# A change to a kernel

A Trainium2 kernel in raw Bass. Each change is traced through the code before it is run; then its result is given, and at the end why.

## The inputs

From the reference program:

~~~python
kernel_name = 'mk_early_fusion_d4_tok_img1024_r4_436ead'
~~~

The reference program's inputs, by name, type and shape:

~~~text
x: float32 [4, 1, 512, 256]
txt: float32 [4, 32, 256]
L0_tok_W_qkv: float32 [256, 768]
L0_tok_b_qkv: float32 [768]
L0_tok_W_out: float32 [256, 256]
L0_tok_b_out: float32 [256]
L0_tok_ln_gamma: float32 [256]
L0_tok_ln_beta: float32 [256]
L0_attn_Wqkv: float32 [768, 256]
L0_attn_Wout: float32 [256, 256]
L0_attn_alpha: float32 [16, 8]
L0_attn_beta: float32 [16, 8]
L0_ffn_t_emb: float32 [4, 256]
L0_ffn_sw1: float32 [256, 512]
L0_ffn_sb1: float32 [512]
L0_ffn_sw3: float32 [256, 512]
L0_ffn_sb3: float32 [512]
L0_ffn_sw2: float32 [512, 256]
L0_ffn_sb2: float32 [256]
L0_ffn_w1: float32 [8, 256, 256]
L0_ffn_b1: float32 [8, 256]
L0_ffn_w2: float32 [8, 256, 256]
L0_ffn_b2: float32 [8, 256]
L1_attn_Wq: float32 [256, 256]
L1_attn_Wk: float32 [256, 256]
L1_attn_Wv: float32 [256, 256]
L1_attn_Wo: float32 [256, 256]
L1_ffn_enc_w: float32 [256, 512]
L1_ffn_enc_b: float32 [512]
L1_ffn_s2c_w: float32 [512, 64]
L1_ffn_s2c_b: float32 [64]
L1_ffn_r_w1: float32 [64, 64]
L1_ffn_r_b1: float32 [64]
L1_ffn_r_w2: float32 [64, 8]
L1_ffn_r_b2: float32 [8]
L1_ffn_e_w1: float32 [8, 64, 256]
L1_ffn_e_b1: float32 [8, 256]
L1_ffn_e_w2: float32 [8, 256, 64]
L1_ffn_e_b2: float32 [8, 64]
L1_ffn_c2s_w: float32 [64, 512]
L1_ffn_c2s_b: float32 [512]
L1_ffn_dec_w: float32 [512, 256]
L1_ffn_dec_b: float32 [256]
L1_ffn_ln_g: float32 [256]
L1_ffn_ln_b: float32 [256]
L2_attn_Wq: float32 [256, 1024]
L2_attn_Wk: float32 [256, 1024]
L2_attn_Wv: float32 [256, 1024]
L2_attn_Wr: float32 [1024, 256]
L2_ffn_ln1_g: float32 [256]
L2_ffn_ln1_b: float32 [256]
L2_ffn_Wqkv: float32 [256, 768]
L2_ffn_bqkv: float32 [768]
L2_ffn_Wo: float32 [256, 256]
L2_ffn_bo: float32 [256]
L2_ffn_ln2_g: float32 [256]
L2_ffn_ln2_b: float32 [256]
L2_ffn_gate_w: float32 [256, 8]
L2_ffn_W1: float32 [8, 256, 1024]
L2_ffn_b1: float32 [8, 1024]
L2_ffn_W2: float32 [8, 1024, 256]
L2_ffn_b2: float32 [8, 256]
L2_ffn_rW1: float32 [256, 1024]
L2_ffn_rb1: float32 [1024]
L2_ffn_rW2: float32 [1024, 256]
L2_ffn_rb2: float32 [256]
L2_ffn_coef_w: float32 [256, 2]
L2_ffn_coef_b: float32 [2]
L3_attn_ln_g: float32 [256]
L3_attn_ln_b: float32 [256]
L3_attn_w_qkv: float32 [768, 256]
L3_attn_b_qkv: float32 [768]
L3_attn_w_ent: float32 [1, 256]
L3_attn_b_ent: float32 [1]
L3_attn_w_out: float32 [256, 256]
L3_attn_b_out: float32 [256]
L3_ffn_w12: float32 [8, 1024, 256]
L3_ffn_w3: float32 [8, 256, 512]
L3_ffn_gate_w: float32 [8, 256]
~~~

## The kernel

This version passes the check below. Parts that the changes do not touch are left out, as marked.

~~~python
import concourse.bass as bass
from concourse import mybir
from contextlib import ExitStack, contextmanager
F32 = mybir.dt.float32
BF16 = mybir.dt.bfloat16
F32R = mybir.dt.float32r
ALU = mybir.AluOpType
ACT = mybir.ActivationFunctionType
AX = mybir.AxisListType
P = 128
B = 4
S_IMG, S_TXT = 512, 32
T = S_IMG + S_TXT
D = 256
KC = D // P
# ... lines 16 to 18 left out
E = 8
# ... lines 20 to 40 left out
STACKS = {"k": (K_PARTS, PART_ROWS), "q": (Q_PARTS, P), "b": (BIAS_PARTS, P)}
# ... lines 42 to 54 left out
def stage(nc, label):
    numbers = []
    with ExitStack() as scope:
        def sb(name, shape, dt):
            return scope.enter_context(nc.sbuf_tensor(f"{label}_{name}", shape, dt))
        def sem(name):
            s = scope.enter_context(nc.semaphore(f"{label}_{name}"))
            numbers.append(s.num)
            return s
# ... lines 64 to 66 left out
class Chain:
    def __init__(self, eng, sem):
        self.eng, self.sem, self.n = eng, sem, 0
    def __call__(self, ins):
        self.n += 1
        ins.then_inc(self.sem, 1)
        self.eng.wait_ge(self.sem, self.n)
def layer_norm(nc, env, label, src, dst, n, eps, gamma=None, beta=None, add_to=None,
               prefetch=()):
# ... lines 76 to 78 left out
    with stage(nc, label) as (block, sb, sem):
# ... lines 80 to 83 left out
        if prefetch:
            @block.sync
            def _(sp):
                for to, of in prefetch:
                    sp.dma_start(to, of).then_inc(prefetched, 16)
                sp.wait_ge(prefetched, 16 * len(prefetch))
# ... lines 90 to 105 left out
        def _(act):
            act.preload_act_table_set("natural_log_exp_and_others")
            for i, (a, b) in enumerate(pieces):
                act.wait_ge(centered, i + 1)
                act.activation(square[:, :, a:b], dst[:, :, a:b], ACT.Square).then_inc(squared, 1)
# ... lines 111 to 140 left out
def attention_order(wide, poly, bias, heads, nch, parts):
# ... lines 142 to 156 left out
        before = None
# ... lines 158 to 173 left out
    else:
        sides = "kqb" if bias else "kq"
        steps += [("dense", side, 0) for side in sides]
        first = ahead(0)
# ... lines 178 to 180 left out
        before, norm = None, None
# ... lines 182 to 209 left out
def attention(nc, env, label, x, n, wqkv, out, causal=False, poly=False, bias=False, wide=False,
# ... lines 211 to 220 left out
    cut = 256 if causal and not wide else n // 2
# ... lines 222 to 239 left out
    with stage(nc, label) as (block, sb, sem):
        sides = () if wide else ("kqb" if bias else "kq")
        high = {s: sb(f"high_{s}", [P, KC, n], F32R) for s in sides}
        low = {s: sb(f"low_{s}", [P, KC, n], F32R) for s in sides}
# ... lines 244 to 260 left out
        pool_step, dve_step = sem("pool_step"), sem("dve_step")
# ... lines 262 to 277 left out
        def mask_into(pe, use, pieces, t, mask):
            lo = toks[t][1]
            first = toks[t][0] + lo
# ... lines 281 to 287 left out
        if prefetch:
            @block.sync
            def _(sp):
                for dst, src in prefetch:
                    sp.dma_start(dst, src).then_inc(prefetched, 16)
                sp.wait_ge(prefetched, 16 * len(prefetch))
        @block.tensor
        def _(pe):
            for step in steps:
# ... lines 297 to 311 left out
                elif kind == "value":
                    _, t, w, _ = step
                    a = toks[t][0]
                    width = 512 if wide else D + (1 if gate else 0)
# ... lines 316 to 429 left out
        def _(act):
            for step in steps:
# ... lines 432 to 444 left out
                elif kind == "stack":
                    _, side, g, h, _ = step
                    if wide:
# ... lines 448 to 450 left out
                        dst, done = (kst, k_high) if side == "k" else (qst, q_high)
                        act.activation(two(dst[g % 2][:, h, :]), both(use, 0, P, n // 2), ACT.Copy).then_inc(done, 1)
# ... lines 453 to 457 left out
                elif kind == "prob":
# ... lines 459 to 466 left out
                    dst = prob[lo:P, (block_no % 2) * heads + h, :]
# ... lines 468 to 479 left out
                elif kind == "ocopy":
# ... lines 481 to 499 left out
                    if cut * 2 == n:
                        act.activation(two(osum[:, g % 2, :]), ps[:, k:k + 2, 0:cut], ACT.Copy).then_inc(sums_copied, 1)
# ... lines 502 to 505 left out
                elif kind == "mrow":
# ... lines 507 to 510 left out
                    src = ps[:, b0:b0 + k, :].bitcast(BF16)
                    act.activation(qst2[g % 2][MAX_ROW:MAX_ROW + 3, h:h + k, :],
                                   src[MAX_ROW:MAX_ROW + 3, :, 0:n], ACT.Copy).then_inc(mrows_ready, 1)
# ... lines 514 to 574 left out
        def _(dve):
            chain = Chain(dve, dve_step)
            for no, step in enumerate(steps):
# ... lines 578 to 580 left out
                if kind == "dense":
                    _, side, mc, _ = step
                    dve.wait_ge(high_ready[side], mc + 1)
                    dve.scalar_tensor_tensor(out=two(low[side][:, mc, :]), in0=both(use, 0, P, n // 2),
                                             scalar=vec({"q": bq, "k": bk, "b": "zero"}[side], mc),
                                             in1=two(high[side][:, mc, :].bitcast(F32)), op0=ALU.add,
                                             op1=ALU.subtract).then_inc(low_ready[side], 1)
                elif kind == "value":
# ... lines 589 to 592 left out
                    src = ps[lo:P, bank(use, 0), 0:nh * hd].rearrange("p (h d) -> p h d", h=nh)
                    dst = value[lo:P, t, w * nh:(w + 1) * nh, 0:hd]
# ... lines 595 to 602 left out
                    if gate:
# ... lines 604 to 606 left out
                        dve.tensor_scalar(dst, dst, gates[lo:P, t:t + 1], None, ALU.mult).then_inc(values_ready, 1)
                elif kind == "stack" and wide:
                    _, side, g, h, _ = step
                    if side == "k":
                        dve.wait_ge(k_high, g + 1)
                        dve.tensor_tensor(two(kst2[g % 2][0:hd, h, :]), both(use, 0, hd, n // 2),
                                          two(kst[g % 2][0:hd, h, :].bitcast(F32)), ALU.subtract).then_inc(k_stacked, 1)
                    else:
                        dve.wait_ge(q_high, g + 1)
                        dve.tensor_tensor(two(qst[g % 2][hd:P, h, :]), both(use, hd, P, n // 2),
                                          two(qst[g % 2][hd:P, h, :].bitcast(F32)), ALU.subtract).then_inc(q_stacked, 1)
# ... lines 618 to 645 left out
def out_projection(nc, env, label, o, n, wo, res, dst, bo="zero", factor=None, parts=4):
    ps, vec = env["ps"], env["vec"]
    pieces = [(0, n // 2), (n // 2, n)]
    with stage(nc, label) as (block, sb, sem):
# ... lines 650 to 660 left out
        def _(dve):
            chain = Chain(dve, step)
            for mc in range(KC):
                dve.wait_ge(projected, mc + 1)
                src = ps[:, 2 * mc:2 * mc + 2, 0:n // 2]
# ... lines 666 to 669 left out
                else:
                    chain(dve.tensor_scalar(scaled[:, :, :], src, vec(bo, mc), factor, ALU.add, ALU.mult))
                    chain(dve.tensor_tensor(d, r, scaled[:, :, :], ALU.add))
def hash_ffn(nc, env, label, x, h, w):
    ps, vec = env["ps"], env["vec"]
    fc, n = 4, T
    half, per = n // 2, n // E
    slots = 4
    pieces = [(0, half), (half, n)]
    steps = [(k, f) for f in range(fc) for k in "ab"] + [("c", mc) for mc in range(KC)]
    for e in range(E):
# ... lines 681 to 683 left out
    steps.append(("d", E - 1))
    def mine(t, c, e):
        lo, hi = sorted((3 * e % E, (3 * e + 3) % E))
        return t[:, c, :].rearrange("p (j r) -> p r j", r=E)[:, lo:hi + 1:hi - lo, :]
    with stage(nc, label) as (block, sb, sem):
        w1 = sb("w1", [P, E, KC, D], F32)
        w2 = sb("w2", [P, E, KC, D], F32)
        gated = sb("gated", [P, fc, n], F32)
        silu = sb("silu", [P, fc, n], F32)
        hidden = sb("hidden", [P, 2, KC, 2 * per], F32)
# ... lines 694 to 696 left out
        w1_loaded = [sem(f"w1_loaded{e}") for e in range(E)]
        w2_loaded = [sem(f"w2_loaded{e}") for e in range(E)]
        silu_ready, gated_ready, hidden_ready, step = map(sem, ("silu_ready", "gated_ready", "hidden_ready", "step"))
        @block.sync
        def _(sp):
            for e in range(E):
                sp.dma_start(w1[:, e, :, :], w["f0_w1"][e].rearrange("(c p) n -> p c n", p=P)).then_inc(w1_loaded[e], 16)
                sp.dma_start(w2[:, e, :, :], w["f0_w2"][e].rearrange("(c p) n -> p c n", p=P)).then_inc(w2_loaded[e], 16)
        @block.tensor
        def _(pe):
            for use, (kind, k) in enumerate(steps):
# ... lines 708 to 710 left out
                if kind in "ab":
                    m = w["f0_sw1"] if kind == "a" else w["f0_sw3"]
                    for i, (a, b) in enumerate(pieces):
                        for c in range(KC):
                            mm = pe.matmul(ps[:, 2 * s + i, 0:half], m[:, c, k * P:k * P + P], x[:, c, a:b],
                                           start=(c == 0), stop=(c == KC - 1))
                elif kind == "c":
                    pe.wait_ge(gated_ready, fc)
                    for i, (a, b) in enumerate(pieces):
                        for f in range(fc):
                            mm = pe.matmul(ps[:, 2 * s + i, 0:half], w["f0_sw2"][:, f, k * P:k * P + P],
                                           gated[:, f, a:b], start=(f == 0), stop=(f == fc - 1))
                elif kind == "u":
                    pe.wait_ge(w1_loaded[k], 16)
                    for f in range(KC):
                        for c in range(KC):
                            mm = pe.matmul(ps[:, 2 * s + f, 0:2 * per].rearrange("p (r j) -> p r j", r=2),
                                           w1[:, k, c, f * P:f * P + P], mine(x, c, k),
                                           start=(c == 0), stop=(c == KC - 1))
                else:
                    pe.wait_ge(w2_loaded[k], 16)
                    pe.wait_ge(hidden_ready, k + 1)
                    for mc in range(KC):
                        for f in range(KC):
                            mm = pe.matmul(ps[:, 2 * s + mc, 0:2 * per], w2[:, k, f, mc * P:mc * P + P],
                                           hidden[:, k % 2, f, :], start=(f == 0), stop=(f == KC - 1))
                mm.then_inc(filled[s], 1)
        @block.scalar
        def _(act):
            for use, (kind, k) in enumerate(steps):
                s = use % slots
                if kind == "a":
                    act.wait_ge(filled[s], use // slots + 1)
                    act.activation(silu[:, k, :].rearrange("p (i w) -> p i w", i=2), ps[:, 2 * s:2 * s + 2, 0:half],
                                   ACT.Silu, bias=vec("f0_sb1", k)).then_inc(silu_ready, 1)
                    act.wait_ge(silu_ready, k + 1)
                    act.sem_inc(freed[s], 1)
                elif kind == "u":
# ... lines 749 to 752 left out
                    for f in range(KC):
                        a = act.activation(hidden[:, k % 2, f, :], ps[:, 2 * s + f, 0:2 * per], ACT.Gelu,
# ... lines 755 to 759 left out
        def _(dve):
            chain = Chain(dve, step)
            for use, (kind, k) in enumerate(steps):
                s = use % slots
                src = ps[:, 2 * s:2 * s + 2, 0:half]
                if kind == "b":
                    dve.wait_ge(filled[s], use // slots + 1)
                    dve.wait_ge(silu_ready, k + 1)
                    dve.scalar_tensor_tensor(out=gated[:, k, :].rearrange("p (i w) -> p i w", i=2), in0=src,
# ... lines 769 to 773 left out
                elif kind == "c":
                    dve.wait_ge(filled[s], use // slots + 1)
                    chain(dve.tensor_scalar(tmp[:, :].rearrange("p (i w) -> p i w", i=2), src, vec("f0_sb2", k), 0.5,
# ... lines 777 to 779 left out
                elif kind == "d":
                    dve.wait_ge(filled[s], use // slots + 1)
                    for mc in range(KC):
# ... lines 783 to 787 left out
def dense_layers(nc, env, label, layers):
    ps, vec = env["ps"], env["vec"]
# ... lines 790 to 792 left out
    with stage(nc, label) as (block, sb, sem):
# ... lines 794 to 796 left out
        def _(pe):
            for use, (li, mc) in enumerate(steps):
                src, rows, weight, m, _, _, _, _ = layers[li]
                s = use % slots
                if mc == 0 and use:
                    pe.wait_ge(evacuated, use)
                elif use >= slots:
                    pe.wait_ge(evacuated, use - slots + 1)
                kcs = src.shape[1]
                for i in range(2):
                    for k in range(kcs):
                        mm = pe.matmul(ps[0:m, 2 * s + i, 0:half], weight[0:rows, k, mc * P:mc * P + m],
                                       src[0:rows, k, i * half:(i + 1) * half], start=(k == 0), stop=(k == kcs - 1))
                mm.then_inc(filled[s], 1)
        @block.scalar
        def _(act):
            for use, (li, mc) in enumerate(steps):
                _, _, _, m, _, dst, func, b = layers[li]
                s = use % slots
                act.wait_ge(filled[s], use // slots + 1)
# ... lines 817 to 823 stand in the diff
    slots = 2
    toks = chunks(T)
    nt = len(toks)
    ne = E + (1 if dense_expert else 0)
    xk = x.shape[1]
    rk = route_x.shape[1]
    rw = E + (2 if dense_expert else 0)
# ... lines 831 to 837 stand in the diff
            if e == 0 and f == early:
                steps += [("turn", 0, 0), ("spread", 0, 0)]
            if e and f == 0:
                steps.append(("spread", e, 0))
            steps.append(("up", e, f))
            if gated:
                steps.append(("up2", e, f))
    if early == hidden_chunks:
        at = 1 + early
        steps[at:at] = [("turn", 0, 0), ("spread", 0, 0)]
    routed = steps.index(("spread", 0, 0))
    hid_bufs = 4
    split = xrows == P
    lag = 2 if split else 1
    with stage(nc, label) as (block, sb, sem):
        logits = sb("logits", [P, nt, rw], F32)
        names = ("left", "chosen", "first", "key", "weight", "pick1")
        left, chosen, first, key, weight, pick1 = [sb(k, [P, nt, E], F32) for k in names]
        top1, top2, mk, total, inv = [sb(k, [P, nt, 1], F32) for k in ("top1", "top2", "mk", "total", "inv")]
        cmax, csum, cinv = [sb(k, [P, nt, 1], F32) for k in ("cmax", "csum", "cinv")]
        coef = sb("coef", [P, nt, 2], F32)
# ... lines 859 to 865 stand in the diff
        if split:
            x_parts = [sb(f"x_{k}", [P, xk, T], F32R) for k in ("high", "low")]
            w1_parts = [sb(f"w1_{k}", [P, 2, xk, width], F32R) for k in ("high", "low")]
# ... lines 869 to 875 stand in the diff
        route_loaded, b2_loaded, prefetched = sem("route_loaded"), sem("b2_loaded"), sem("prefetched")
        w1_loaded = [sem(f"w1_loaded{i}") for i in range(2)]
        w2_loaded = [sem(f"w2_loaded{i}") for i in range(2)]
        chain_sem, logits_ready, exp_ready, diff_ready, comb_ready, comb_t_ready = map(
            sem, ("chain", "logits_ready", "exp_ready", "diff_ready", "comb_ready", "comb_t_ready"))
        cleared, spread_ready, act_ready, hidden_ready, expert_up, down_done, acc_ready, out_step = map(
# ... lines 882 to 896 stand in the diff
                if e == 2:
                    for dst, src in prefetch:
                        sp.dma_start(dst, src).then_inc(prefetched, 16)
                if e >= 2 and split:
# ... lines 901 to 907 stand in the diff
                    sp.wait_ge(w2_split, e)
                sp.dma_start(w2b[:, e % w2_bufs, :, :], w2[e].rearrange("(c p) n -> p c n", p=P))\
                    .then_inc(w2_loaded[e % 2], 16)
            if prefetch:
                sp.wait_ge(prefetched, 16 * len(prefetch))
        def last_read(use):
            kind, e, f = steps[use]
            no = e * hidden_chunks + f
            return {"logit": (logits_read, 1), "turn": (comb_t_ready, 2), "spread": (spread_ready, e + 1),
                    "up": (act_ready, no + 1), "up2": (product_ready, no + 1)}[kind]
# ... lines 918 to 936 stand in the diff
        def _(pe):
            def down(e, f):
                pe.wait_ge(hidden_ready, e * hidden_chunks + f + 1)
                if f == 0 and split:
                    pe.wait_ge(w2_split, e + 1)
                elif f == 0:
                    pe.wait_ge(w2_loaded[e % 2], 16 * (e // 2 + 1))
                no = e * hidden_chunks + f
                last = no == ne * hidden_chunks - 1 and b2 is None
                for mc in range(mcs):
                    for i in range(2):
                        if split:
                            for j, (w, hid) in enumerate(products(w2_parts, hidden_parts)):
                                mm = pe.matmul(acc(mc, i), w[:, e % 2, f, mc * P:mc * P + om],
                                               hid[:, no % hid_bufs, i * half:(i + 1) * half],
                                               start=(no == 0 and j == 0), stop=(last and j == 2))
                            continue
                        mm = pe.matmul(acc(mc, i), w2b[:, e % 2, f, mc * P:mc * P + om],
                                       hidden[:, no % hid_bufs, i * half:(i + 1) * half], start=(no == 0), stop=last)
                mm.then_inc(down_done, 1)
            pending = []
            for use, (kind, e, f) in enumerate(steps):
                s = use % slots
# ... lines 960 to 966 stand in the diff
                                           w_route[0:route_rows, k, :], start=(k == 0), stop=(k == rk - 1),
                                           skip_group_check=True)
                elif kind == "turn":
                    pe.wait_ge(comb_ready, 1)
                    for t, (a, rows) in enumerate(toks):
                        i = a // BANK
                        mm = pe.transpose(ps[0:9, 2 * s + i, a - i * BANK:a - i * BANK + rows], comb[0:rows, t, :],
                                          c32("ident")[0:rows, 0:rows])
                elif kind == "spread":
                    if e == 0:
                        pe.wait_ge(comb_t_ready, 2)
                    for i in range(2):
                        mm = pe.matmul(ps[:, 2 * s + i, 0:half], c32("pick")[0:9, e * P:e * P + P],
                                       comb_t[:, i * half:(i + 1) * half], start=True, stop=True)
                else:
                    if f == 0 and kind == "up" and split:
                        pe.wait_ge(*((w1_split, e) if e else (w1_first_split, 1)))
                        if e == 0:
                            pe.wait_ge(x_split, 1)
                    elif f == 0 and kind == "up":
                        pe.wait_ge(w1_loaded[e % 2], 16 * (e // 2 + 1))
                    off = (hidden_chunks * P if kind == "up2" else 0) + f * P
                    for i in range(2):
                        for k in range(xk):
                            if split:
                                for j, (w, xp) in enumerate(products(w1_parts, x_parts)):
                                    mm = pe.matmul(ps[:, 2 * s + i, 0:half], w[:, e % 2, k, off:off + P],
                                                   xp[:, k, i * half:(i + 1) * half], start=(k == 0 and j == 0),
                                                   stop=(k == xk - 1 and j == 2))
                                continue
                            mm = pe.matmul(ps[:, 2 * s + i, 0:half], w1b[0:xrows, e % 2, k, off:off + P],
                                           x[0:xrows, k, i * half:(i + 1) * half], start=(k == 0), stop=(k == xk - 1))
                mm.then_inc(filled[s], 1)
                if kind == ("up2" if gated else "up"):
                    pending.append((e, f))
                    while len(pending) > lag and use > routed:
                        down(*pending.pop(0))
            while pending:
                down(*pending.pop(0))
            if b2 is not None:
                pe.wait_ge(b2_loaded, 16)
                for mc in range(mcs):
                    for i in range(2):
                        mm = pe.matmul(acc(mc, i), b2_rows[0:ne, mc * P:mc * P + om],
                                       comb_t[0:ne, i * half:(i + 1) * half], start=False, stop=True)
                mm.then_inc(acc_ready, 1)
            else:
                pe.wait_ge(down_done, ne * hidden_chunks)
                pe.sem_inc(acc_ready, 1)
        @block.scalar
        def _(act):
            def high_part(no):
                act.wait_ge(weighted, no + 1)
                if no >= hid_bufs:
# ... lines 1021 to 1031 stand in the diff
                a = act.activation(coef[:, :, :], coef[:, :, :], ACT.Exp)
            a.then_inc(exp_ready, 1)
            for use, (kind, e, f) in enumerate(steps):
                s = use % slots
                no = e * hidden_chunks + f
                src = ps[:, 2 * s:2 * s + 2, 0:half]
                if kind == "turn":
                    act.wait_ge(filled[s], use // slots + 1)
                    act.activation(comb_t[:, 0:BANK], ps[0:9, 2 * s, :], ACT.Copy).then_inc(comb_t_ready, 1)
                    act.activation(comb_t[:, BANK:T], ps[0:9, 2 * s + 1, 0:T - BANK], ACT.Copy).then_inc(comb_t_ready, 1)
                elif kind == "spread":
                    act.wait_ge(filled[s], use // slots + 1)
                    if e >= 2:
                        act.wait_ge(hidden_ready, (e - 1) * hidden_chunks)
                    act.activation(spread[:, e % 2, :].rearrange("p (i w) -> p i w", i=2), src, ACT.Copy)\
                        .then_inc(spread_ready, 1)
                elif kind == "up":
                    act.wait_ge(filled[s], use // slots + 1)
                    if no >= hid_bufs and split:
                        act.wait_ge(hidden_ready, no - hid_bufs + 1)
                    elif no >= hid_bufs:
                        act.wait_ge(down_done, no - hid_bufs + 1)
                    dst = (gate_act if gated else hidden)[:, no % hid_bufs, :]
                    args = {} if b1 is None else {"bias": vec(b1, no)}
                    act.activation(dst.rearrange("p (i w) -> p i w", i=2), src, func, **args).then_inc(act_ready, 1)
                    if split:
# ... lines 1058 to 1063 stand in the diff
        def _(dve):
            chain = Chain(dve, chain_sem)
            def low_part(no):
                dve.wait_ge(high_ready, no + 1)
                b = no % hid_bufs
                dve.tensor_tensor(hidden_parts[1][:, b, :], hidden[:, b, :], hidden_parts[0][:, b, :].bitcast(F32),
                                  ALU.subtract).then_inc(hidden_ready, 1)
            def over_experts(t):
                return t[:, :, 0:1].to_broadcast([P, nt, E])
            chain(dve.memset(logits[:, :, :], 0.0))
            chain(dve.memset(comb[:, :, :], 0.0))
            dve.wait_ge(filled[0], 1)
            for t, (a, rows) in enumerate(toks):
                chain(dve.tensor_copy(logits[0:rows, t, :], ps[0:rows, 0, 16 * t:16 * t + rw]))
            dve.sem_inc(logits_read, 1)
            if route_b:
                bias_row = row(route_b)
                nb = 2 if dense_expert else E
                off = E if dense_expert else 0
                for t in range(nt):
                    chain(dve.tensor_tensor(logits[:, t, off:off + nb], logits[:, t, off:off + nb], bias_row, ALU.add))
            lg = logits[:, :, 0:E]
            chain(dve.tensor_reduce(top1[:, :, :], lg, op=ALU.max, axis=AX.X))
            chain(dve.tensor_tensor(left[:, :, :], lg, over_experts(top1), ALU.subtract))
            if dense_expert:
                lc = logits[:, :, E:E + 2]
                chain(dve.tensor_reduce(cmax[:, :, :], lc, op=ALU.max, axis=AX.X))
                chain(dve.tensor_tensor(coef[:, :, :], lc, cmax[:, :, 0:1].to_broadcast([P, nt, 2]), ALU.subtract))
            dve.sem_inc(diff_ready, 1)
            if split:
                dve.wait_ge(x_high_ready, 1)
                dve.tensor_tensor(x_parts[1][:, :, :], x[:, :, :], x_parts[0][:, :, :].bitcast(F32), ALU.subtract)\
                    .then_inc(x_split, 1)
                dve.wait_ge(w1_high_ready, 1)
                dve.tensor_tensor(w1_parts[1][:, 0, :, :], w1b[:, 0, :, :], w1_parts[0][:, 0, :, :].bitcast(F32),
                                  ALU.subtract).then_inc(w1_first_split, 1)
            def pick_first(dst, of, best):
# ... lines 1101 to 1104 left out
                chain(dve.tensor_tensor(dst, key[:, :, :], over_experts(mk), ALU.is_equal))
            pick_first(pick1[:, :, :], lg, top1)
            if top == 2:
# ... lines 1108 to 1110 left out
                pick_first(first[:, :, :], chosen[:, :, :], top2)
                chain(dve.tensor_tensor(pick1[:, :, :], pick1[:, :, :], first[:, :, :], ALU.add))
            dve.wait_ge(exp_ready, 1)
            if top == 2:
# ... lines 1115 to 1117 left out
                chain(dve.tensor_tensor(comb[:, :, 0:E], weight[:, :, :], over_experts(inv), ALU.mult))
            else:
# ... lines 1120 to 1125 left out
                chain(dve.tensor_tensor(comb[:, :, 0:E], pick1[:, :, :], over_experts(inv), ALU.mult))
                chain(dve.tensor_copy(comb[:, :, E:E + 1], coef[:, :, 1:2]))
            dve.sem_inc(comb_ready, 1)
            for use, (kind, e, f) in enumerate(steps):
                s = use % slots
                no = e * hidden_chunks + f
                if kind != ("up2" if gated else "up"):
                    continue
                buf = hidden[:, no % hid_bufs, :]
                weights = spread[:, e % 2, :]
                dve.wait_ge(act_ready, no + 1)
                if gated:
                    g = gate_act[:, no % hid_bufs, :]
                    dve.wait_ge(filled[s], use // slots + 1)
                    if no >= hid_bufs and not split:
                        dve.wait_ge(down_done, no - hid_bufs + 1)
                    dve.tensor_tensor(buf.rearrange("p (i w) -> p i w", i=2), ps[:, 2 * s:2 * s + 2, 0:half],
                                      g.rearrange("p (i w) -> p i w", i=2), ALU.mult).then_inc(product_ready, 1)
                    dve.wait_ge(product_ready, no + 1)
                if f == 0:
                    dve.wait_ge(spread_ready, e + 1)
                if not split:
                    dve.tensor_tensor(buf, buf, weights, ALU.mult).then_inc(hidden_ready, 1)
                    continue
                dve.tensor_tensor(buf, buf, weights, ALU.mult).then_inc(weighted, 1)
                if no:
                    low_part(no - 1)
            if split:
                low_part(ne * hidden_chunks - 1)
            dve.wait_ge(acc_ready, 1)
            for mc in range(mcs):
                src = ps[0:om, 4 + 2 * mc:6 + 2 * mc, 0:half]
                finish(dve, chain, mc, src)
def build(nc, a):
# ... lines 1160 to 1163 left out
    with ExitStack() as scope:
        def sb(name, shape, dt=F32):
            return scope.enter_context(nc.sbuf_tensor(name, shape, dt))
        ps = scope.enter_context(nc.psum_tensor("banks", [P, 8, BANK], F32))
        vectors, rows = sb("vectors", [P, vec_n]), sb("rows", [P, row_n])
        consts, consts16 = sb("consts", [P, c_n]), sb("consts16", [P, c16_n], BF16)
        h, xa, xb = sb("h", [P, KC, T]), sb("xa", [P, KC, T]), sb("xb", [P, KC, T])
        ab = sb("alpha_beta_sb", [24, D])
        wqkv = [sb(f"wqkv{k}", [P, KC, 3 * D + 1]) for k in range(2)]
        wo = [sb(f"wo{k}", [P, 4, D]) for k in range(2)]
        place = {"tok": 0, "a0": 1, "a1": 0, "a2": 1, "a3": 0}
# ... lines 1175 to 1185 left out
        def weights(label):
            k = place[label]
            width = a[f"{label}_qkv"].shape[-1]
            return [(wqkv[k][:, :, 0:width], a[f"{label}_qkv"]), (wo[k][:, :, :], a[f"{label}_o"])]
        env = {"ps": ps, "vec": vec, "row": row, "c": c, "c16": c16, "pick_parts": pick_parts, "alpha_beta": ab}
        with stage(nc, "load") as (block, sb2, sem):
            loads = [(vectors[:, :], a["vectors"]), (rows[:, :], a["rows"]), (consts[:, :], a["consts"]),
                     (consts16[:, :], a["consts16"]), (ab[:, :], a["alpha_beta"])]
            loads += weights("tok")
            raw = {k: sb2(f"raw_{k}", [P, 2, 8, w], F32) for k, (_, w) in STACKS.items()}
            loaded, stacks_loaded = sem("loaded"), sem("stacks_loaded")
            rounded = sem("rounded")
            @block.sync
            def _(sp):
                for k, t in raw.items():
                    sp.dma_start(t[:, :, :, :], a[f"stack_{k}"]).then_inc(stacks_loaded, 16)
                for dst, src in loads:
                    sp.dma_start(dst, src).then_inc(loaded, 16)
                sp.wait_ge(loaded, 16 * len(loads))
            @block.vector
            def _(dve):
                dve.wait_ge(stacks_loaded, 16 * len(raw))
                for k, t in raw.items():
                    dve.tensor_copy(stacks[k][:, :, :, :], t[:, :, :, :]).then_inc(rounded, 1)
        with nc.Fori(0, B) as b:
            with stage(nc, "input") as (block, _, sem):
                loaded = sem("loaded")
                @block.sync
                def _(sp):
                    sp.dma_start(h[:, :, 0:S_IMG], a["x"][b]).then_inc(loaded, 16)
                    sp.dma_start(h[:, :, S_IMG:T], a["txt"][b]).then_inc(loaded, 16)
                    sp.wait_ge(loaded, 32)
            def small_attention(label, x, n, res, dst, bo="zero", factor=None, gamma=None, **kw):
                o = scope2.enter_context(nc.sbuf_tensor(f"{label}_o", [P, 4, n], F32))
                k = place[label]
                attention(nc, env, label, x, n, wqkv[k], o, **kw)
                out_projection(nc, env, f"{label}_out", o, n, wo[k], res, dst, bo=bo, factor=factor)
            with ExitStack() as scope2:
                small_attention("tok", h, S_IMG, h, h, bo="tok_bo", bq="tok_bq", bk="tok_bk", bv="tok_bv",
                                exp_scale=HD ** -0.5, prefetch=weights("a0"))
            layer_norm(nc, env, "ln_tok", h, h, S_IMG, "eps5", "tok_g", "tok_b")
            layer_norm(nc, env, "ln_a0", h, xa, T, "eps5")
            with ExitStack() as scope2:
                small_attention("a0", xa, T, h, h, causal=True, bias=True, exp_scale=HD ** -0.5,
                                prefetch=weights("a1"))
            with ExitStack() as scope2:
                f0 = {k: scope2.enter_context(nc.sbuf_tensor(f"{k}_sb", list(a[k].shape), F32))
                      for k in ("f0_sw1", "f0_sw3", "f0_sw2")}
                layer_norm(nc, env, "ln_f0", h, xa, T, "eps5",
                           prefetch=[(t[:, :, :], a[k]) for k, t in f0.items()])
                hash_ffn(nc, env, "f0", xa, h, {**f0, "f0_w1": a["f0_w1"], "f0_w2": a["f0_w2"]})
            layer_norm(nc, env, "ln_a1", h, xa, T, "eps5")
            with ExitStack() as scope2:
                small_attention("a1", xa, T, h, h, causal=True, poly=True, exp_scale=HD ** -0.5,
                                prefetch=weights("a2"))
            with ExitStack() as scope2:
                def sb2(name, shape):
                    return scope2.enter_context(nc.sbuf_tensor(name, shape, F32))
                f1 = {k: sb2(f"{k}_sb", list(a[k].shape)) for k in
                      ("f1_enc_w", "f1_s2c_w", "f1_r_w1", "f1_c2s_w", "f1_dec_w")}
                spikes = sb2("spikes", [P, 4, T])
                cont, rh, moe_out = sb2("cont", [64, 1, T]), sb2("rh", [64, 1, T]), sb2("moe_out", [64, 1, T])
                layer_norm(nc, env, "ln_f1", h, xa, T, "eps5",
                           prefetch=[(t[:, :, :], a[k]) for k, t in f1.items()])
                dense_layers(nc, env, "f1_in", [
                    (xa, P, f1["f1_enc_w"], P, 4, spikes, ACT.Sigmoid, "f1_enc"),
                    (spikes, P, f1["f1_s2c_w"], 64, 1, cont, ACT.Identity, "f1_s2c"),
                    (cont, 64, f1["f1_r_w1"], 64, 1, rh, ACT.Relu, "f1_rb1")])
                def keep(dve, chain, mc, src):
                    chain(dve.tensor_copy(moe_out[:, 0, :].rearrange("p (i w) -> p i w", i=2), src))
                moe(nc, env, "m1", cont, 64, rh, 64, a["f1_r_w2"], "f1_rb2", 2, a["f1_e_w1"], a["f1_e_w2"], 2, 64,
                    ACT.Relu, b1="f1_eb1", b2=a["f1_e_b2"], finish=keep)
# ... lines 1258 to 1270 stand in the diff
            layer_norm(nc, env, "ln_a2x", h, xa, T, "eps5")
            layer_norm(nc, env, "ln_a2", xa, xb, T, "eps5", "a2_g1", "a2_b1")
# ... lines 1273 to 1297 stand in the diff
                def _(sp):
                    sp.dma_start(a["out"][b], h[:, :, :]).then_inc(stored, 16)
                    sp.wait_ge(stored, 16)
def kernel(**inputs):
    import ml_dtypes
    import numpy as np
    import concourse.bacc as bacc
    from concourse.bass_utils import run_bass_kernel_spmd
    i = {k: np.asarray(v) for k, v in inputs.items()}
    f32 = np.float32
    def halves(w, p=P):
        return np.ascontiguousarray(w.reshape(-1, p, w.shape[-1]).transpose(1, 0, 2))
    def by_partition(v, p=P):
        v = v.reshape(-1, p).T
        return np.concatenate([v, np.zeros((P - p, v.shape[1]), f32)]) if p < P else v
    def head_rows(w):
        out = np.zeros((4, VW, 4, w.shape[-1]), f32)
        out[:, :HD] = w.reshape(4, 4, HD, -1).transpose(1, 2, 0, 3)
        return out.reshape(P, 4, -1)
    def twice(w):
        return np.repeat(w.reshape(D, NH, 1, HD2), 2, 2).reshape(D, -1)
    tok_w = i["L0_tok_W_qkv"].reshape(D, NH, 3, HD).transpose(0, 2, 1, 3).reshape(D, 3 * D)
    tok_b = i["L0_tok_b_qkv"].reshape(NH, 3, HD).transpose(1, 0, 2).reshape(3, D)
    a2_b = i["L2_ffn_bqkv"].reshape(3, D)
    a3_b = i["L3_attn_b_qkv"].reshape(3, D)
    vectors = {
        "zero": np.zeros((P, 4), f32), "eps5": np.full((P, 1), 1e-5, f32), "eps6": np.full((P, 1), 1e-6, f32),
# ... lines 1325 to 1333 left out
        "f1_g": by_partition(i["L1_ffn_ln_g"]), "f1_b": by_partition(i["L1_ffn_ln_b"]),
        "a2_g1": by_partition(i["L2_ffn_ln1_g"]), "a2_b1": by_partition(i["L2_ffn_ln1_b"]),
        "a2_bq": by_partition(a2_b[0]), "a2_bk": by_partition(a2_b[1]), "a2_bo": by_partition(i["L2_ffn_bo"]),
        "a2_g2": by_partition(i["L2_ffn_ln2_g"]), "a2_b2": by_partition(i["L2_ffn_ln2_b"]),
        "f2_b1": np.concatenate([by_partition(i["L2_ffn_b1"]), by_partition(i["L2_ffn_rb1"])], 1),
# ... lines 1339 to 1341 left out
    rows = {"tok_bv": tok_b[2], "a2_bv": a2_b[2], "a3_bv": a3_b[2], "f1_rb2": i["L1_ffn_r_b2"],
            "f2_coefb": i["L2_ffn_coef_b"], "a3_ent": i["L3_attn_b_ent"], "falling": np.arange(E, 0, -1, dtype=f32)}
# ... lines 1344 to 1365 left out
    consts = {"mean": np.full((P, P), 1 / D, f32), "ident": eye, "sum_rows": sum_rows, "trig_k": trig_k,
# ... lines 1367 to 1370 left out
    for side, (order, width) in STACKS.items():
        stacks[side] = np.zeros((P, 2, 8, width), f32)
# ... lines 1373 to 1386 left out
    arrays = {
        "x": np.ascontiguousarray(i["x"].reshape(B, S_IMG, KC, P).transpose(0, 3, 2, 1)),
        "txt": np.ascontiguousarray(i["txt"].reshape(B, S_TXT, KC, P).transpose(0, 3, 2, 1)),
# ... lines 1390 to 1394 left out
        "alpha_beta": ab.reshape(24, D),
# ... lines 1396 to 1402 left out
        "w2_qkv": halves(np.concatenate([twice(i["L2_attn_Wq"]), twice(i["L2_attn_Wk"]), i["L2_attn_Wv"]], 1)),
# ... lines 1404 to 1411 left out
        "f2_route": np.concatenate([i["L2_ffn_gate_w"], i["L2_ffn_coef_w"]], 1),
        "f2_w1": np.concatenate([i["L2_ffn_W1"], i["L2_ffn_rW1"][None]]),
        "f2_w2": np.concatenate([i["L2_ffn_W2"], i["L2_ffn_rW2"][None]]),
        "f2_b2": np.concatenate([i["L2_ffn_b2"], i["L2_ffn_rb2"][None]]),
        "f3_route": i["L3_ffn_gate_w"].T, "f3_w1": i["L3_ffn_w12"].transpose(0, 2, 1),
        "f3_w2": i["L3_ffn_w3"].transpose(0, 2, 1),
# ... lines 1418 to 1420 left out
    for name, v in arrays.items():
        v = np.ascontiguousarray(v)
        fed[f"in_{name}"] = v
        aps[name] = nc.dram_tensor(f"in_{name}", v.shape, mybir.dt.from_np(v.dtype), kind="ExternalInput").ap()
    aps["out"] = nc.dram_tensor("out_0", (B, P, KC, T), F32, kind="ExternalOutput").ap()
# ... lines 1426 to 1428 left out
    return np.ascontiguousarray(got.transpose(0, 3, 2, 1).reshape(B, T, D))
~~~

## The check

Each version is built for the chip and then run in the instruction-level simulator with its race detector on. The run must end, and the outputs must be finite and agree with the reference within bounds. A version can fail by a data race, a semaphore race, a deadlock, NaN or inf, wrong values, a read of memory that it has not written, or a refusal by the build. The simulator fills memory that was never written with NaN and refuses most reads of bytes that still belong to an earlier tile. The race detector takes semaphore waits and drains, with what follows from them, as order. Queue order serves between TensorE's matmuls and transposes, except in the row-tile case below; on another engine it does not order a compute instruction's write after an earlier compute instruction's read, whatever the distance. It also counts as data races, when nothing orders them, two engines on one PSUM bank and 32-partition quadrant, reads included; two matmuls from different row tiles of one tiling mode into one bank and quadrant; and two Pool instructions in which different Q7 cores both read or both write the same 16 partitions, the cores being counted from each operand's start partition. A wait on an engine's compute instruction covers its earlier compute instructions. Most reads of SBUF or PSUM bytes last written under another tensor's name are refused, padding included.

## Change 1, to the kernel above

~~~diff
--- before.py
+++ after.py
@@ -817,7 +817,7 @@
                 act.activation(dst[0:m, mc, :].rearrange("p (i w) -> p i w", i=2), ps[0:m, 2 * s:2 * s + 2, 0:half],
                                func, bias=vec(b, mc)[0:m]).then_inc(evacuated, 1)
 def moe(nc, env, label, x, xrows, route_x, route_rows, route_w, route_b, top, w1, w2, hidden_chunks, outw, func,
-        b1=None, b2=None, dense_expert=False, gated=False, finish=None,
+        b1=None, b2=None, dense_expert=False, gated=False, finish=None, loaded=None,
         prefetch=()):
     ps, vec, c32, row = env["ps"], env["vec"], env["c"], env["row"]
     half = T // 2
@@ -831,7 +831,7 @@
     width = hidden_chunks * (2 if gated else 1) * P
     mcs = -(-outw // P)
     om = min(outw, P)
-    early = 1 if gated else min(3, hidden_chunks)
+    early = 1 if gated else min(4, hidden_chunks)
     steps = [("logit", 0, 0)]
     for e in range(ne):
         for f in range(hidden_chunks):
@@ -859,7 +859,7 @@
         comb = sb("comb", [P, nt, 9], F32)
         comb_t = sb("comb_t", [9, T], F32)
         spread = sb("spread", [P, 2, T], F32)
-        w1b = sb("w1b", [P, 2, xk, width], F32)
+        w_route, w1b = loaded or (sb("w_route", [P, rk, rw], F32), sb("w1b", [P, 2, xk, width], F32))
         w2_bufs = 1 if split else 2
         w2b = sb("w2b", [P, w2_bufs, hidden_chunks, outw], F32)
         hidden = sb("hidden", [P, hid_bufs, T], F32)
@@ -869,7 +869,6 @@
             w2_parts = [sb(f"w2_{k}", [P, 2, hidden_chunks, outw], F32R) for k in ("high", "low")]
             hidden_parts = [sb(f"hidden_{k}", [P, hid_bufs, T], F32R) for k in ("high", "low")]
         gate_act = sb("gate_act", [P, hid_bufs, T], F32) if gated else None
-        w_route = sb("w_route", [P, rk, rw], F32)
         b2_rows = sb("b2_rows", [9, outw], F32) if b2 is not None else None
         filled = [sem(f"filled{i}") for i in range(slots)]
         logits_read, product_ready = sem("logits_read"), sem("product_ready")
@@ -882,15 +881,15 @@
             sem, ("cleared", "spread_ready", "act_ready", "hidden_ready", "expert_up", "down_done", "acc_ready",
                   "out_step"))
         x_high_ready, x_split, weighted, high_ready = map(sem, ("x_high_ready", "x_split", "weighted", "high_ready"))
-        pool_step, w1_split, w2_split = sem("pool_step"), sem("w1_split"), sem("w2_split")
-        w1_high_ready, w1_first_split = sem("w1_high_ready"), sem("w1_first_split")
+        w1_split, w2_split = sem("w1_split"), sem("w2_split")
+        w1_high_ready, w2_high_ready = sem("w1_high_ready"), sem("w2_high_ready")
+        w1_first_split = sem("w1_first_split")
         acc = lambda mc, i: ps[0:om, 4 + 2 * mc + i, 0:half]
         @block.sync
         def _(sp):
-            if split:
-                sp.dma_start(w1b[:, 0, :, :], w1[0].rearrange("(c p) n -> p c n", p=P)).then_inc(w1_loaded[0], 16)
-            sp.dma_start(w_route[0:route_rows, :, :], route_w.rearrange("(c p) n -> p c n", p=route_rows))\
-                .then_inc(route_loaded, 16)
+            if not loaded:
+                sp.dma_start(w_route[0:route_rows, :, :], route_w.rearrange("(c p) n -> p c n", p=route_rows))\
+                    .then_inc(route_loaded, 16)
             if b2 is not None:
                 sp.dma_start(b2_rows[0:ne, :], b2).then_inc(b2_loaded, 16)
             for e in range(ne):
@@ -901,7 +900,7 @@
                     sp.wait_ge(*((w1_first_split, 1) if e == 2 else (w1_split, e - 2)))
                 elif e >= 2:
                     sp.wait_ge(down_done, (e - 1) * hidden_chunks)
-                if e or not split:
+                if e or not loaded:
                     sp.dma_start(w1b[0:xrows, e % 2, :, :], w1[e].rearrange("(c p) n -> p c n", p=xrows))\
                         .then_inc(w1_loaded[e % 2], 16)
                 if e and split:
@@ -918,19 +917,14 @@
         if split:
             @block.gpsimd
             def _(pool):
-                chain = Chain(pool, pool_step)
                 for e in range(ne):
-                    for raw, parts, loaded, done in ((w1b, w1_parts, w1_loaded, w1_split),
-                                                     (w2b, w2_parts, w2_loaded, w2_split)):
+                    for raw, parts, high_ready_w, done in ((w1b, w1_parts, w1_high_ready, w1_split),
+                                                           (w2b, w2_parts, w2_high_ready, w2_split)):
                         if e == 0 and raw is w1b:
                             continue
-                        pool.wait_ge(loaded[e % 2], 16 * (e // 2 + 1))
-                        if e >= 2:
-                            pool.wait_ge(down_done, (e - 1) * hidden_chunks)
-                        high, low = parts[0][:, e % 2, :, :], parts[1][:, e % 2, :, :]
-                        raw = raw[:, e % raw.shape[1], :, :]
-                        chain(pool.tensor_copy(high, raw))
-                        pool.tensor_tensor(low, raw, high.bitcast(F32), ALU.subtract).then_inc(done, 1)
+                        pool.wait_ge(high_ready_w, e + 1)
+                        pool.tensor_tensor(parts[1][:, e % 2, :, :], raw[:, e % raw.shape[1], :, :],
+                                           parts[0][:, e % 2, :, :].bitcast(F32), ALU.subtract).then_inc(done, 1)
         def products(w, x):
             return ((w[0], x[0]), (w[0], x[1]), (w[1], x[0]))
         @block.tensor
@@ -960,7 +954,8 @@
                 if use >= slots:
                     pe.wait_ge(*last_read(use - slots))
                 if kind == "logit":
-                    pe.wait_ge(route_loaded, 16)
+                    if not loaded:
+                        pe.wait_ge(route_loaded, 16)
                     for t, (a, rows) in enumerate(toks):
                         for k in range(rk):
                             mm = pe.matmul(ps[0:rows, 2 * s, 16 * t:16 * t + rw], route_x[0:route_rows, k, a:a + rows],
@@ -1021,11 +1016,19 @@
                     act.wait_ge(down_done, no - hid_bufs + 1)
                 act.activation(hidden_parts[0][:, no % hid_bufs, :], hidden[:, no % hid_bufs, :], ACT.Copy)\
                     .then_inc(high_ready, 1)
+            def high_weights(e, second):
+                raw, parts = (w2b, w2_parts) if second else (w1b, w1_parts)
+                if e >= 2:
+                    act.wait_ge(down_done, (e - 1) * hidden_chunks)
+                if e or second:
+                    act.wait_ge((w2_loaded if second else w1_loaded)[e % 2],
+                                16 * (e // 2 + (1 if second or e % 2 else 0)))
+                act.activation(parts[0][:, e % 2, :, :], raw[:, e % raw.shape[1], :, :], ACT.Copy)\
+                    .then_inc(w2_high_ready if second else w1_high_ready, 1)
             whole = []
             if split:
                 act.activation(x_parts[0][:, :, :], x[:, :, :], ACT.Copy).then_inc(x_high_ready, 1)
-                act.wait_ge(w1_loaded[0], 16)
-                act.activation(w1_parts[0][:, 0, :, :], w1b[:, 0, :, :], ACT.Copy).then_inc(w1_high_ready, 1)
+                high_weights(0, False)
             act.wait_ge(diff_ready, 1)
             a = act.activation(weight[:, :, :], left[:, :, :], ACT.Exp)
             if dense_expert:
@@ -1058,6 +1061,12 @@
                         whole.append(no)
                         while len(whole) > 1 and use > routed:
                             high_part(whole.pop(0))
+                        if no == 0:
+                            high_weights(0, True)
+                        if f == 2 and e + 1 < ne:
+                            high_weights(e + 1, False)
+                        if f == hidden_chunks - 1 and e + 1 < ne:
+                            high_weights(e + 1, True)
             for no in whole:
                 high_part(no)
         @block.vector
@@ -1258,13 +1267,13 @@
                 dense_layers(nc, env, "f1_out", [
                     (moe_out, 64, f1["f1_c2s_w"], P, 4, spikes, ACT.Sigmoid, "f1_c2s"),
                     (spikes, P, f1["f1_dec_w"], P, 2, xa, ACT.Sigmoid, "f1_dec")])
-            layer_norm(nc, env, "ln_f1_out", xa, xb, T, "eps5", "f1_g", "f1_b", add_to=h)
             with ExitStack() as scope2:
                 o = scope2.enter_context(nc.sbuf_tensor("w2_o", [P, NH // 2, T], F32))
                 wr = scope2.enter_context(nc.sbuf_tensor("w2_r_sb", list(a["w2_r"].shape), F32))
                 w = scope2.enter_context(nc.sbuf_tensor("w2_qkv_sb", list(a["w2_qkv"].shape), F32))
-                layer_norm(nc, env, "ln_w2", h, xa, T, "eps5",
-                           prefetch=[(w[:, c, :], a["w2_qkv"][:, c, :]) for c in range(KC)])
+                layer_norm(nc, env, "ln_f1_out", xa, xb, T, "eps5", "f1_g", "f1_b", add_to=h,
+                           prefetch=[(w[:, 0, :], a["w2_qkv"][:, 0, :])])
+                layer_norm(nc, env, "ln_w2", h, xa, T, "eps5", prefetch=[(w[:, 1, :], a["w2_qkv"][:, 1, :])])
                 attention(nc, env, "w2", xa, T, w, o, causal=True, wide=True, exp_scale=HD2 ** -0.5,
                           prefetch=[(wr[:, :, :], a["w2_r"])])
                 out_projection(nc, env, "w2_out", o, T, wr, h, h, parts=NH // 2)
@@ -1273,25 +1282,35 @@
             with ExitStack() as scope2:
                 small_attention("a2", xb, T, xa, xa, bo="a2_bo", bq="a2_bq", bk="a2_bk", bv="a2_bv",
                                 exp_scale=HD ** -0.5, prefetch=weights("a3"))
-            layer_norm(nc, env, "ln_f2", xa, xb, T, "eps5", "a2_g2", "a2_b2")
+            def expert_inputs(stack, label, width, n):
+                route = stack.enter_context(nc.sbuf_tensor(f"{label}_route_sb", [P, KC, n], F32))
+                first = stack.enter_context(nc.sbuf_tensor(f"{label}_w1_sb", [P, 2, KC, width], F32))
+                sources = a[f"{label}_route"], a[f"{label}_w1"][0]
+                return (route, first), [(dst, src.rearrange("(c p) n -> p c n", p=P))
+                                        for dst, src in zip((route[:, :, :], first[:, 0, :, :]), sources)]
             def add_both(dve, chain, mc, src):
                 d = h[:, mc, :]
                 chain(dve.tensor_tensor(d, d, xa[:, mc, :], ALU.add))
                 d = d.rearrange("p (i w) -> p i w", i=2)
                 chain(dve.tensor_tensor(d, d, src, ALU.add))
-            moe(nc, env, "m2", xb, P, xb, P, a["f2_route"], "f2_coefb", 1, a["f2_w1"], a["f2_w2"], 8, D, ACT.Gelu,
-                b1="f2_b1", b2=a["f2_b2"], dense_expert=True, finish=add_both)
+            with ExitStack() as scope2:
+                buffers, prefetch = expert_inputs(scope2, "f2", 8 * P, E + 2)
+                layer_norm(nc, env, "ln_f2", xa, xb, T, "eps5", "a2_g2", "a2_b2", prefetch=prefetch)
+                moe(nc, env, "m2", xb, P, xb, P, a["f2_route"], "f2_coefb", 1, a["f2_w1"], a["f2_w2"], 8, D,
+                    ACT.Gelu, b1="f2_b1", b2=a["f2_b2"], dense_expert=True, finish=add_both, loaded=buffers)
             layer_norm(nc, env, "ln_a3x", h, xa, T, "eps5")
             layer_norm(nc, env, "ln_a3", xa, xb, T, "eps6", "a3_g", "a3_b")
             with ExitStack() as scope2:
                 small_attention("a3", xb, T, h, h, bo="a3_bo", factor=0.1, causal=True, bq="a3_bq", bk="a3_bk",
                                 bv="a3_bv", gate="a3_ent", exp_scale=HD ** -0.5 / 0.1)
-            layer_norm(nc, env, "ln_f3", h, xa, T, "eps5")
             def add_one(dve, chain, mc, src):
                 d = h[:, mc, :].rearrange("p (i w) -> p i w", i=2)
                 chain(dve.tensor_tensor(d, d, src, ALU.add))
-            moe(nc, env, "m3", xa, P, xa, P, a["f3_route"], None, 2, a["f3_w1"], a["f3_w2"], 4, D, ACT.Silu,
-                gated=True, finish=add_one, prefetch=weights("tok"))
+            with ExitStack() as scope2:
+                buffers, prefetch = expert_inputs(scope2, "f3", 2 * 4 * P, E)
+                layer_norm(nc, env, "ln_f3", h, xa, T, "eps5", prefetch=prefetch)
+                moe(nc, env, "m3", xa, P, xa, P, a["f3_route"], None, 2, a["f3_w1"], a["f3_w2"], 4, D, ACT.Silu,
+                    gated=True, finish=add_one, loaded=buffers, prefetch=weights("tok"))
             with stage(nc, "output") as (block, _, sem):
                 stored = sem("stored")
                 @block.sync
~~~

### Trace

1. The hunks, in the diff's order.
 - `moe` gains `loaded=None`.
 - `early` becomes `min(4, hidden_chunks)` when not gated. For m1 (2 chunks) it stays 2, for m2 (8 chunks) it goes from 3 to 4, and for m3 (gated) it stays 1.
 - `w_route, w1b` come from `loaded`, or are allocated in the stage.
 - `pool_step` goes and `w2_high_ready` comes.
 - The sync queue skips the route load and the w1[0] load when `loaded`.
 - Pool keeps only the low-part subtracts; the high copies move to ScalarE as `high_weights`.
 - PE skips the `route_loaded` wait when `loaded`.
 - `build` moves the w2_qkv, route and first-expert w1 loads into layer_norm prefetches.

2. Names. Inside `moe`, the old Pool loop used `loaded` as a loop variable local to `_`; the new loop uses `high_ready_w`, so the parameter is not shadowed there. `loaded or (...)` on a tuple of two tensors tests only the tuple's length. `if not loaded` does the same. In `build`, `loaded` inside the input stage is a separate name. m1 passes no `loaded`, and its `x1 rows` are 64, so `split` is False: `if e or not loaded` loads every expert, and route is loaded as before.

3. w1b semaphore counts for m2 and m3. Expert 0 no longer increments `w1_loaded[0]`. Expert 1 gives `w1_loaded[1]` 16, expert 2 gives `w1_loaded[0]` 16, expert 3 gives `w1_loaded[1]` 32. `high_weights(e, False)` waits for 16 * (e//2 + (1 if odd else 0)): e=1 gives 16 on [1], e=2 gives 16 on [0], e=3 gives 32, e=4 gives 32 on [0], e=8 gives 64. These match. For w2, `16 * (e // 2 + 1)` gives 16 on [0] for e=0 and on [1] for e=1, as each expert loads w2 in turn. They match too.

4. Does every reader of w1b free it before the reload? The sync queue at e>=2 with split waits `w1_first_split >= 1` for e=2 and `w1_split >= e-2` for later ones. The raw slot e%2 last held expert e-2. `w1_split` counts Pool's subtracts for e=1, 2, ..., so value e-2 means expert e-2 is split. Pool's subtract follows `w1_high_ready >= e+1`, which follows ScalarE's read of the same raw slot; ScalarE's read is thus covered by transitivity. For e=2 DVE's first subtract waits `w1_high_ready >= 1` after ScalarE's read. The w2 slot is single (`w2_bufs` 1): `sp.wait_ge(w2_split, e)` before loading w2[e] covers experts 0 to e-1. It closes.

5. `w1_high_ready` now reaches 9 in m2. DVE waits `>= 1`, which the first increment meets; later increments come from the same engine in order. Pool waits e+1 for e from 1. `w2_high_ready` waits are e+1 from 0. One incrementing engine each, so no count is met by different engines.

6. Parts overwrite. `w1_parts[0]` slot e%2 is rewritten for expert e while PE may still read expert e-2. `high_weights` waits `down_done >= (e-1)*hidden_chunks`, meaning all downs of experts 0..e-2 are done. PE order puts the up matmuls of e-2 before its last down, and a wait on an engine's compute instruction covers its earlier compute instructions. Readers of the high part on Pool for e-2: `done` had to be reached before PE used them (`pe.wait_ge(w1_split, e)`, `w2_split, e+1`), so transitively ordered. For e-2 = 0, w1's low part is by DVE with `w1_first_split`, waited by PE. Pool's write to the low part follows `high_ready_w`, hence the same `down_done`. It closes for both weights.

7. Deadlock test on ScalarE. Steps per expert in m2: spread e (for e>0), up e 0..7. At f=2 of expert e, ScalarE calls `high_weights(e+1, False)`, needing `down_done >= e*8` for e+1 >= 2. For e=1 that is 8: all downs of expert 0. PE pends with lag 2: after issuing up(e,f), downs through two items earlier run. Down (0,7), number 7, is popped once pending exceeds 2, after up number 10 is filled: up(1,2) is number 10 and pending is then 8, 9, 10 after popping 7... with pending [7,8,9,10] the length 4 exceeds 2, so pops leave two: [9,10]. So after up(1,2) is issued PE runs down 8. Down 7 ran after up(1,1). Down 7 needs `hidden_ready >= 8`, so DVE low_part(7), which needs `high_ready >= 8`; ScalarE's high_part(7) runs after act no 8, at which `whole` is popped to one. DVE runs low_part(7) after weighting no 8, which is (1,0). So down 7 needs only acts through no 8. ScalarE at no 10 has passed this. PE reaching down 7 requires up(1,1), number 9, issued, with its PSUM slot freed by `act_ready`; satisfied. At up(1,0) PE waits `w1_split >= 1`, from Pool after ScalarE's `high_weights(1, False)` issued at no=2. No cycle.

8. At f=7 of expert e ScalarE calls `high_weights(e+1, True)`, needing `down_done >= e*8` (satisfied already) and the load of w2[e+1], which waits `w2_split >= e+1`. Pool's loop order is w2(0), w1(1), w2(1), w1(2): w2(0) needs `w2_high_ready` 1, from ScalarE at no 0. The sync order for e=1 loads w1[1], then waits `w2_split` 1, then w2[1]. For e=2 sync waits `w1_first_split`, loads w1[2], waits `w2_split` 2, which needs ScalarE's w2 high at no 7. ScalarE's w1(2) at (1,2) needs the w1[2] load, ready early. For e=3, sync waits `w1_split >= 1`, earlier. Down(1,0) needs `w2_split >= 2`: Pool w2(1) follows ScalarE at (0,7). Fine, except for `down 8` needed while acts wait: high_part(no) waits, in unseen lines, on `down_done` at `no >= hid_bufs`.

9. That wait matters with `early`. Can four early chunks exhaust hid_bufs = 4? For m2, early=4 places turn and spread before up(0,4): steps are logit, up 0..3, turn, spread, up 4. Acts 0..3 write hidden slots 0..3 with no wait. At use of up 3 `use > routed` is False, so `whole` holds [0,1,2,3] and PE pending holds 4. Turn needs `comb_ready`, from DVE, which depends on `exp_ready`, given by ScalarE before its loop. Spread follows. Act for no=4 waits `hidden_ready >= 1` under split: hidden_ready 1 needs low_part(0), which needs `high_ready >= 1`, that is high_part(0) on ScalarE. When does ScalarE issue high_part(0)? Only after the activation of an "up" with `use > routed`, which is the up no=4 itself, since `whole` is popped only in that branch.

10. Is that a cycle? ScalarE at use of up(0,4): `if no >= hid_bufs and split: act.wait_ge(hidden_ready, no - hid_bufs + 1)`, with no=4, hid_bufs=4: waits `hidden_ready >= 1`. `hidden_ready` rises only in `low_part` under split, by DVE after `dve.wait_ge(high_ready, no + 1)`. `high_ready` rises only in `high_part`. The spread branch of ScalarE, printed in full, does not call `high_part`; neither does turn. The popping loop is `while len(whole) > 1 and use > routed: high_part(whole.pop(0))`, after the activation. The printed diff context shows its `whole.append(no)` directly above, inside the `if split:` that follows the activation. ScalarE therefore waits on something it would issue only later.

11. The exact `routed` check: steps indices for m2 are logit 0, up 0..3 at 1..4, turn 5, spread 6, up 4 at 7. `early == hidden_chunks` is False (4 vs 8), so `if e == 0 and f == early` places them before up(0,4). routed = 6; up(0,3) has use 4, not above 6. With the old early=3: turn and spread came before up(0,3), whose act no=3 needs no wait, and after it high_part(0..2) ran, raising `high_ready` to 3. So the old value just fitted and the new one does not. DVE, meanwhile, sits in its loop at no=1: after weighting 1 it calls low_part(0) and waits `high_ready >= 1`, and nothing raises it.

12. Remaining places. Prefetch of w1 high needs layer_norm's sync end-wait; the sync block waits `prefetched` in full. m1's early is 2 as before. m3: early=1, unaffected. Moving w1b and route into a scope outside the stage keeps their sizes, and `w2_qkv` split by chunk writes both halves before attention. Raw names are written by the layer_norm prefetch under the same tensor. None of these fails earlier.

13. Forecast: ScalarE in m2 stops at the activation of up(0,4), waiting `hidden_ready >= 1`, while DVE waits `high_ready >= 1`, which ScalarE issues only after that activation. This holds on every schedule, so the run should hang.

Verdict before the run: it deadlocks (chance of passing: 3 in 100).

### Result

The version deadlocked.

~~~text
DeadlockException: Deadlock detected!
simulate(): machine quiescent with 34 timeline(s) still parked — deadlock:
  core 0 I-11102: parked on SemWait { wait: SyncWait { sync_type: semaphore, id: 139, ant_name: Some("m2_w2_split"), wait_mode: sem_ge_imm, wait_value: Some(2), wait_reg: None }, receive_overhead_ns: 0 }
  core 0 I-11134: parked on SemWait { wait: SyncWait { sync_type: semaphore, id: 141, ant_name: Some("m2_w2_high_ready"), wait_mode: sem_ge_imm, wait_value: Some(2), wait_reg: None }, receive_overhead_ns: 35 }
  core 0 I-11253: parked on SemWait { wait: SyncWait { sync_type: semaphore, id: 145, ant_name: Some("m2_hidden_ready"), wait_mode: sem_ge_imm, wait_value: Some(1), wait_reg: None }, receive_overhead_ns: 12 }
[cut]
~~~

## Trying a fix

Step 10 found this. The cut message's `m2_hidden_ready` wait for 1 fits its missing first low part; `m2_w2_high_ready` and `m2_w2_split` at 2 await ScalarE's chunk 7. A repair must issue `high_part(0)` before activation 4; the spread branch does, keeping `early` at 4.

~~~diff
--- before.py
+++ after.py
@@ -1049,4 +1049,6 @@
                     act.activation(spread[:, e % 2, :].rearrange("p (i w) -> p i w", i=2), src, ACT.Copy)\
                         .then_inc(spread_ready, 1)
+                    while len(whole) > 1:
+                        high_part(whole.pop(0))
                 elif kind == "up":
                     act.wait_ge(filled[s], use // slots + 1)
~~~

After the first spread, ScalarE issues high parts 0 to 2. DVE can weight each, since `spread_ready` is raised first, and `low_part(0)` then frees activation 4. Later spreads find one entry in `whole`, and m1 none, so no other order changes. No tile or count grows. The remaining risk is a race or a wait in m2 or m3 that the deadlock hid; the weight counts and reload waits close when followed through both, so passing is likely. Chance of passing: 84 in 100.

The patched version passed the check.

The run confirms the forecast: m2 gets past the cycle and all later stages pass the check; no chip ran it. The patch cures the fault and keeps `early` at 4 and every hunk of the change. It only moves ScalarE's high parts 0 to 2 ahead of up 4, so that activation runs later in ScalarE's queue. The try's "must" holds only for a ring of four: with `hid_bufs` at 5, activation 4 would write an unused slot and need no `hidden_ready` wait; that was not run. The separate hunks were not tested alone, and no other printed place needs the same mend.

## Why change 1 failed

ScalarE runs its queue as a strict FIFO, as the Trainium skill's page on TensorE states, so an instruction behind a blocked wait cannot release that wait. With `early` 3, up 3 came after the spread and needed no `hidden_ready` wait, and its activation was followed by `high_part(0)` to `high_part(2)`. A chip would hang too: the skill's page on debugging hangs names unsatisfiable semaphore waits as a cause.

The trace in hindsight. The forecast was right, decided by steps 9 to 11. The printed `m2_hidden_ready` wait for 1 agrees with it but does not single out ScalarE: PE's `down(0, 0)`, popped after up 4, waits for the same count. False details:
- Step 1: "moves the w2_qkv": `ln_w2` already prefetched both chunks of w2_qkv; only chunk 0 moves, to `ln_f1_out`.
- Step 7: "with pending [7,8,9,10] the length 4 exceeds 2": after up 10 the list is [8, 9, 10] and only 8 is popped; down 7 is popped after up 9, not "after up number 10 is filled". "freed by `act_ready`": up(1,1) stands two uses after spread 1, so it waits `spread_ready` 2.
- Step 8: "in unseen lines": `if no >= hid_bufs:` and its `down_done` wait are printed.
- Step 9: "That wait matters" points at this `down_done` wait; the blocker is `hidden_ready`, as the step's own later lines say.
- Step 12: "Prefetch of w1 high": the prefetch loads raw w1[0]; ScalarE makes the high part.

The message also fits step 8's Pool and sync order.

To carry over. When a change lets more chunks start before a gate such as `use > routed`, compare their number with the buffer ring (`hid_bufs`): the first reuse must not wait, directly or through another engine, on work that the same engine issues only after that reuse.
